# A change to a kernel

A Trainium2 kernel in raw Bass. Each change is traced through the code before it is run; then its result is given, and at the end why.

## The inputs

The reference program's inputs, by name, type and shape:

~~~text
x: float32 [32, 128, 128]
cond_1024: float32 [32, 128]
ctx_1024: float32 [32, 77, 128]
mask_BxS_bf0: bool [32, 128]
mask_BxS2_bf0: bool [32, 77]
L0_xcond_q_mu: float32 [1, 1, 128]
L0_xcond_q_logsig: float32 [1, 1, 128]
L0_xcond_lnkv_g: float32 [128]
L0_xcond_lnkv_b: float32 [128]
L0_xcond_lnq_g: float32 [128]
L0_xcond_lnq_b: float32 [128]
L0_xcond_lnm_g: float32 [128]
L0_xcond_lnm_b: float32 [128]
L0_xcond_lnp_g: float32 [128]
L0_xcond_lnp_b: float32 [128]
L0_xcond_wk: float32 [128, 128]
L0_xcond_bk: float32 [128]
L0_xcond_wv: float32 [128, 128]
L0_xcond_bv: float32 [128]
L0_xcond_wq: float32 [128, 128]
L0_xcond_bq: float32 [128]
L0_xcond_wu: float32 [128, 128]
L0_xcond_bu: float32 [128]
L0_xcond_w1: float32 [128, 128]
L0_xcond_b1: float32 [128]
L0_xcond_w2: float32 [128, 128]
L0_xcond_b2: float32 [128]
L0_ffn_Wq: float32 [128, 256]
L0_ffn_bq: float32 [256]
L0_ffn_bn_gamma: float32 [32]
L0_ffn_bn_beta: float32 [32]
L0_ffn_sub_key0: float32 [32, 16]
L0_ffn_sub_key1: float32 [32, 16]
L0_ffn_expert_down: float32 [128, 128]
L0_ffn_expert_up: float32 [128, 128]
L1_xcond_attn1_wq: float32 [128, 1024]
L1_xcond_attn1_wk: float32 [128, 1024]
L1_xcond_attn1_wv: float32 [128, 1024]
L1_xcond_attn1_wo: float32 [1024, 128]
L1_xcond_attn1_bo: float32 [128]
L1_xcond_attn2_wq: float32 [128, 1024]
L1_xcond_attn2_wk: float32 [128, 1024]
L1_xcond_attn2_wv: float32 [128, 1024]
L1_xcond_attn2_wo: float32 [1024, 128]
L1_xcond_attn2_bo: float32 [128]
L1_xcond_ff_w1: float32 [128, 1024]
L1_xcond_ff_b1: float32 [1024]
L1_xcond_ff_w2: float32 [512, 128]
L1_xcond_ff_b2: float32 [128]
L1_xcond_norm1_w: float32 [128, 256]
L1_xcond_norm1_b: float32 [256]
L1_xcond_norm2_w: float32 [128, 256]
L1_xcond_norm2_b: float32 [256]
L1_xcond_norm3_w: float32 [128, 256]
L1_xcond_norm3_b: float32 [256]
L1_ffn_W_qkv: float32 [128, 384]
L1_ffn_b_qkv: float32 [384]
L1_ffn_W_gate: float32 [128, 8]
L1_ffn_b_gate: float32 [8]
L1_ffn_W_experts: float32 [8, 128, 128]
L1_ffn_b_experts: float32 [8, 128]
L2_xcond_W: float32 [128, 128]
L2_xcond_kernel: float32 [256, 384]
L2_xcond_recurrent_kernel: float32 [128, 384]
L2_xcond_bias: float32 [384]
L2_ffn_gate_w: float32 [128, 8]
L2_ffn_gate_b: float32 [8]
L2_ffn_w1: float32 [8, 128, 512]
L2_ffn_b1: float32 [8, 512]
L2_ffn_w2: float32 [8, 512, 128]
L2_ffn_b2: float32 [8, 128]
L3_xcond_n1_w: float32 [6, 256, 128]
L3_xcond_n1_b: float32 [6, 256]
L3_xcond_n2_w: float32 [6, 256, 128]
L3_xcond_n2_b: float32 [6, 256]
L3_xcond_n3_w: float32 [6, 256, 128]
L3_xcond_n3_b: float32 [6, 256]
L3_xcond_qkv_w: float32 [6, 384, 128]
L3_xcond_so_w: float32 [6, 128, 128]
L3_xcond_cq_w: float32 [6, 128, 128]
L3_xcond_ck_w: float32 [6, 128, 128]
L3_xcond_cv_w: float32 [6, 128, 128]
L3_xcond_co_w: float32 [6, 128, 128]
L3_xcond_f1_w: float32 [6, 512, 128]
L3_xcond_f1_b: float32 [6, 512]
L3_xcond_f2_w: float32 [6, 128, 512]
L3_xcond_f2_b: float32 [6, 128]
L3_ffn_W_fc: float32 [512, 128]
L3_ffn_ln_w: float32 [512]
L3_ffn_ln_b: float32 [512]
L3_ffn_W_proj: float32 [128, 512]
~~~

## The kernel

This version passes the check below. Parts that the changes do not touch are left out, as marked.

~~~python
from contextlib import ExitStack
import numpy as np
import concourse.bass as bass
from concourse import mybir
SECTIONS = "ACDEFGHI"
F32 = mybir.dt.float32
U8 = mybir.dt.uint8
BF16 = mybir.dt.bfloat16
F16 = mybir.dt.float16
ALU = mybir.AluOpType
ACT = mybir.ActivationFunctionType
AX = mybir.AxisListType
B = 32
S = 128
D = 128
CL = 77
U = 4
NG = B // U
UC = U * CL
# ... lines 20 to 31 left out
SIGNALS = [
    "loaded", "loaded_q", "stored", "vector_step", "scalar_step", "pool_step",
    "var_ready", "rstd_ready", "z_ready", "z_scaled", "drop_ready", "zT_done", "xnT_ready",
    "scores_done", "shifted", "exp_done", "turned", "pT_ready", "pv_done", "o_normed",
    "proj_done", "proj_read", "k_done", "k_read", "v_done", "v_read", "q_done", "q_read",
    "rope_done", "spread", "o_turned", "oT_ready", "mix_done", "mix_added",
    "hid_done", "hid_ready", "ffn_done", "ffn_added", "gate_done", "gate_ready",
    "upd_done", "upd_ready", "expert_done", "expert_ready", "x_ready", "gram_done",
    "peaks_turned", "half_peaked", "shift_ready", "again_done", "o_read", "o_flipped",
    "peaks_ready", "low_ready", "masked_a", "masked_v", "saved", "table_ready", "outer_ready", "cand_ready",
    "h_high", "h_middle", "h_low", "c_high", "c_middle", "c_low", "w_high", "w_low", "den_done", "later_ready",
]
class Steps:
    def __init__(self, eng, sem):
        self.eng, self.sem, self.n = eng, sem, 0
    def __call__(self, ins):
        ins.then_inc(self.sem, 1)
        self.n += 1
        self.eng.wait_ge(self.sem, self.n)
def build(nc, dram, out):
    with ExitStack() as ctx:
        def sb(name, shape, dt=F32, scope=ctx):
            return scope.enter_context(nc.sbuf_tensor(name, shape, dt))
        sem = {name: ctx.enter_context(nc.semaphore(name)) for name in SIGNALS}
# ... lines 56 to 63 left out
        ctx_tm = ctx_rows[0:CL]
        ctxT = sb("ctxT", [D, B * CL])
        condT = sb("condT", [D, B])
        ident = sb("ident", [128, 128])
# ... lines 68 to 95 left out
        def ln_vector(dve, step, r, src, dst=None, rows=128, n=U):
# ... lines 97 to 122 left out
        def attn_tensor(pe, a, keys, q_of, k_of, v_of):
# ... lines 124 to 131 left out
            def turn(n):
                N = NU * a + n
                pe.wait_ge(sem["exp_done"], N + 1)
# ... lines 135 to 157 left out
        def attn_vector(dve, step, a, keys, o_of):
            def shift(n):
# ... lines 160 to 167 left out
                nc.vector.tensor_tensor(
                    e[:, n % 2, 0:HL * keys].rearrange("p (h k) -> p h k", h=HL), view,
                    m.unsqueeze(2).broadcast_to([128, HL, keys]), ALU.subtract).then_inc(sem["shifted"], 1)
# ... lines 171 to 185 left out
        def attn_scalar(act, a, keys, scale):
            def exponential(n):
                act.wait_ge(sem["shifted"], NU * a + n + 1)
                nc.scalar.activation(e[:, n % 2, 0:HL * keys], e[:, n % 2, 0:HL * keys], ACT.Exp,
                                     scale=scale).then_inc(sem["exp_done"], 1)
# ... lines 191 to 201 left out
        def mask_keys(eng, src, km, blocks, at):
            for m in range(QUAD):
                if eng == "vector" and m < 2:
                    nc.vector.tensor_scalar(km[:, m, at], src[:, at], blocks[:, m:m + 1], None, ALU.mult).then_inc(sem["masked_v"], 1)
                if eng == "scalar" and m >= 2:
                    nc.scalar.activation(km[:, m, at], src[:, at], ACT.Copy, scale=blocks[:, m:m + 1]).then_inc(sem["masked_a"], 1)
# ... lines 208 to 216 left out
        def small_tensor(pe, first, units, keys, q_of, km_of, vt_of, low_of, ready, ready_values, meanwhile=None, area_free=None):
            rows = lambda r: slice(ROWS * r, ROWS * (r + 1))
            def scores(u):
# ... lines 220 to 223 left out
                if N >= 2:
                    pe.wait_ge(sem["exp_done"], 2 * N - 3)
# ... lines 226 to 240 left out
            def again(u):
# ... lines 242 to 245 left out
                if N >= 1:
                    pe.wait_ge(sem["exp_done"], 2 * N)
# ... lines 248 to 256 left out
            def values(u, half):
# ... lines 258 to 260 left out
                pe.wait_ge(sem["exp_done"], 2 * N + half + 1)
                if half == 0 and N >= 1:
                    pe.wait_ge(sem["o_normed"], N)
                for c in range(2):
                    r = 2 * half + c
                    for s in range(QUAD):
                        last = nc.tensor.matmul(ps[PAD_COLS * s:PAD_COLS * (s + 1), FLAT, r * S:(r + 1) * S], vt_of(u)[0:keys, QUAD * r + s, :],
                                                e[0:keys, half, (QUAD * c + s) * S:(QUAD * c + s + 1) * S], start=True, stop=True,
                                                skip_group_check=True)
# ... lines 270 to 295 left out
        def small_vector(dve, step, first, units, keys, o_of, meanwhile=None):
# ... lines 297 to 306 left out
            def split_peaks(u):
                step(nc.vector.tensor_copy(parts[:, :, 0:QUAD], by_group(peak[:])))
                nc.vector.tensor_tensor(parts[:, :, QUAD:2 * QUAD], by_group(peak[:]), parts[:, :, 0:QUAD],
                                        ALU.subtract).then_inc(sem["peaks_ready"], 1)
            def spread_peaks(u):
                dve.wait_ge(sem["peaks_turned"], first + u + 1)
                nc.vector.tensor_tensor(shift[:], ps[:, PEAKS, 0:S].unsqueeze(1).broadcast_to([128, QUAD, S]),
                                        own_row[:].unsqueeze(2).broadcast_to([128, QUAD, S]), ALU.mult).then_inc(sem["shift_ready"], 1)
            def norm(u):
# ... lines 316 to 318 left out
                nc.vector.tensor_tensor(o_of(u).rearrange("p (h d) -> p h d", d=HD), p[:, :, 0:HD],
                                        den[:].unsqueeze(2).broadcast_to([128, NH, HD]), ALU.mult).then_inc(sem["o_normed"], 1)
# ... lines 321 to 332 left out
        def small_scalar(act, first, units, keys, low=None, meanwhile=None):
            def exponential(u, half):
# ... lines 335 to 338 left out
                nc.scalar.activation(e[0:keys, half, :], ps[0:keys, AGAIN[half]:AGAIN[half] + 2, :].rearrange("p b t -> p (b t)"), ACT.Exp,
                                     bias=low(u) if low else 0.0).then_inc(sem["exp_done"], 1)
# ... lines 341 to 360 left out
        def bias_rows(step, wide, src=None):
            n = wide.shape[1]
            raw, hi, mid, at = bias_raw[:, 0:n], bias_part[:, 0, 0:n], bias_part[:, 1, 0:n], wide[0:3, :]
# ... lines 364 to 382 left out
        with nc.Block() as block:
            @block.sync
            def _(sp):
                sp.dma_start(ident[:], dram["ident"]).then_inc(sem["loaded"], 16)
                sp.dma_start(ctx_tm, dram["ctx_1024"].rearrange("b t d -> t b d")).then_inc(sem["loaded"], 16)
# ... lines 388 to 418 left out
        def stage_slots():
            with ExitStack() as st:
# ... lines 421 to 450 left out
                with nc.Block() as block:
                    @block.sync
                    def _(sp):
                        for n in names:
                            sp.dma_start(w[n][:], dram["L0_xcond_" + n]).then_inc(sem["loaded"], 16)
                        for n in cols:
                            sp.dma_start(col[n][:], dram["L0_xcond_" + n].unsqueeze(1)).then_inc(sem["loaded"], 16)
# ... lines 458 to 481 left out
                def at(k, j):
# ... lines 483 to 485 left out
                with nc.Fori(0, NG // 2) as g2:
                    with nc.Block() as block:
                        @block.vector
                        def _(dve):
# ... lines 490 to 520 left out
                            dve.wait_ge(sem["zT_done"], at(0, 1))
# ... lines 522 to 524 left out
                            for j in range(2):
                                dve.wait_ge(sem["v_done"], at(0, j))
                                nc.vector.tensor_copy(v1s[j][:, :, 0:D], per(bank(j, 2))[0:CL]).then_inc(sem["v_read"], 1)
                            for it in range(3):
                                ln(3 * it + 2, rows_of, signal="z_ready", shared=True)
                                for j in range(2):
                                    am, attn = ams[j], attns[j]
                                    dve.wait_ge(sem["scores_done"], at(it, j))
                                    step(nc.vector.tensor_reduce(am[:], per(bank(j, 2))[0:CL], AX.X, ALU.max, negate=True))
                                    nc.vector.tensor_scalar(am[:], am[:], float(D) ** 0.5, None, ALU.mult).then_inc(sem["shifted"], 1)
                                for j in range(2):
                                    ar, attn = ars[j], attns[j]
                                    dve.wait_ge(sem["exp_done"], at(it, j))
# ... lines 538 to 541 left out
                                for j in range(2):
                                    dve.wait_ge(sem["upd_done"], at(it, j))
# ... lines 544 to 546 left out
                                    nc.vector.tensor_tensor(zns[j][:, :, 0:D].rearrange("p (b u) d -> p b u d", b=2), up[:, :, :, 0:D],
                                                            ur4.unsqueeze(3).broadcast_to([128, 2, 2, D]), ALU.mult).then_inc(sem["o_normed"], 1)
                                for j in range(2):
                                    dve.wait_ge(sem["mix_done"], at(it, j))
                                    step(add_in(j))
                                ln(3 * it + 3, rows_of, signal="z_ready", shared=True)
                                for j in range(2):
                                    dve.wait_ge(sem["ffn_done"], at(it, j))
# ... lines 555 to 564 left out
                            for j in range(2):
                                dve.wait_ge(sem["gram_done"], at(0, j))
# ... lines 567 to 575 left out
                        def _(act):
# ... lines 577 to 586 left out
                            for j in range(2):
                                act.wait_ge(sem["zT_done"], at(0, j))
                                nc.scalar.activation(cTs[j][:], ps[:, bank(j, 0), 0:UC], ACT.Identity, bias=col["lnkv_b"][:],
                                                     scale=col["lnkv_g"][:]).then_inc(sem["xnT_ready"], 1)
                            for j in range(2):
                                act.wait_ge(sem["k_done"], at(0, j))
                                nc.scalar.activation(kTs[j][:], ps[:, bank(j, 1), 0:UC], ACT.Identity, bias=col["bk"][:]).then_inc(sem["k_read"], 1)
                            for it in range(3):
                                normalise(2 * it + 1, lambda u: xss[1][:, u, :])
                                for j in range(2):
                                    act.wait_ge(sem["zT_done"], at(2 * it + 1, j))
                                    turned(j, "lnq_b", "lnq_g").then_inc(sem["xnT_ready"], 1)
                                for j in range(2):
                                    act.wait_ge(sem["q_done"], at(it, j))
                                    nc.scalar.activation(qTs[j][:], ps[:, bank(j, 1), :], ACT.Identity, bias=col["bq"][:]).then_inc(sem["q_read"], 1)
                                for j in range(2):
                                    act.wait_ge(sem["shifted"], at(it, j))
# ... lines 604 to 606 left out
                                    last.then_inc(sem["exp_done"], 1)
                                for j in range(2):
                                    act.wait_ge(sem["o_turned"], at(it, j))
                                    turned(j, "bv").then_inc(sem["oT_ready"], 1)
                                normalise(2 * it + 2, lambda u: xss[1][:, u, :])
                                for j in range(2):
                                    act.wait_ge(sem["zT_done"], at(2 * it + 2, j))
                                    turned(j, "lnm_b", "lnm_g").then_inc(sem["xnT_ready"], 1)
                                for j in range(2):
                                    act.wait_ge(sem["hid_done"], at(it, j))
                                    nc.scalar.activation(qTs[j][:], ps[:, bank(j, 1), :], ACT.Gelu, bias=col["b1"][:]).then_inc(sem["hid_ready"], 1)
                        @block.tensor
                        def _(pe):
# ... lines 620 to 633 left out
                            for j in range(2):
                                pe.wait_ge(sem["xnT_ready"], at(0, j))
# ... lines 636 to 640 left out
                            pe.wait_ge(sem["k_read"], at(0, 1))
                            pe.wait_ge(sem["v_read"], at(0, 1))
                            for it in range(3):
                                turn(2 * it + 1)
                                for j in range(2):
                                    pe.wait_ge(sem["xnT_ready"], at(2 * it + 1, j))
                                    nc.tensor.matmul(ps[:, bank(j, 1), :], w["wq"][:], xnTs[j][:], start=True, stop=True).then_inc(sem["q_done"], 1)
                                for j in range(2):
                                    pe.wait_ge(sem["q_read"], at(it, j))
# ... lines 650 to 663 left out
                                    last.then_inc(sem["o_turned"], 1)
# ... lines 665 to 668 left out
                                for j in range(2):
                                    pe.wait_ge(sem["xnT_ready"], at(2 * it + 2, j))
                                    nc.tensor.matmul(ps[:, bank(j, 1), :], w["w1"][:], xnTs[j][:], start=True, stop=True).then_inc(sem["hid_done"], 1)
                                for j in range(2):
                                    pe.wait_ge(sem["hid_ready"], at(it, j))
                                    through(j, qTs[j], "w2", b2).then_inc(sem["ffn_done"], 1)
                            for j in range(2):
                                pe.wait_ge(sem["x_ready"], at(0, j))
# ... lines 677 to 683 left out
        def stage_product_keys():
            QH, KEYS, HALF, TOP, E = 8, 32, 16, 4, D
            QD = 2 * HALF
            NQ = QH * QD
            CELLS = 2 * QH
            PAD, TAKEN = 3e38, -3e38
            with ExitStack() as st:
# ... lines 691 to 720 left out
                ex = sb("C_ex", [128, 2, CELLS, KEYS], scope=st)
# ... lines 722 to 727 left out
                with nc.Block() as block:
# ... lines 729 to 739 left out
                    def _(dve):
# ... lines 741 to 772 left out
                        nc.vector.tensor_copy(keys4[:], keys[:].rearrange("p a r -> p (a r)").unsqueeze(1).broadcast_to([KEYS, 4, QD])).then_inc(sem["z_ready"], 1)
# ... lines 774 to 776 left out
                        nc.vector.tensor_tensor(kblk[:], keysT[:].unsqueeze(1).broadcast_to([128, 8, KEYS]),
                                                blocks[:].unsqueeze(2).broadcast_to([128, 8, KEYS]), ALU.mult).then_inc(sem["table_ready"], 1)
# ... lines 779 to 808 left out
                with nc.Fori(0, NG) as g:
                    with nc.Block() as block:
                        @block.vector
                        def _(dve):
                            step = Steps(dve, sem["vector_step"])
                            ln_vector(dve, step, 0, lambda u: x_all[:, g * U + u, :]).then_inc(sem["z_ready"], 1)
                            def select(u):
# ... lines 816 to 820 left out
                                nc.vector.tensor_tensor(cand[:, b, :, 0:KEYS], ps[:, b, :].rearrange("p (c k) -> p c k", k=KEYS),
                                                        rn[:, b, :].unsqueeze(2).broadcast_to([128, CELLS, KEYS]), ALU.mult).then_inc(sem["cand_ready"], 1)
# ... lines 823 to 830 left out
                                dve.wait_ge(sem["exp_done"], u + 1)
# ... lines 832 to 840 left out
                            def weigh(u):
                                b = u % 2
                                dve.wait_ge(sem["outer_ready"], u + 1)
# ... lines 844 to 858 left out
                        def _(pool):
                            ln_pool(pool, 0)
                            for u in range(U):
# ... lines 862 to 873 left out
                                last.then_inc(sem["outer_ready"], 1)
                        @block.scalar
                        def _(act):
# ... lines 877 to 880 left out
                            for u in range(U):
# ... lines 882 to 885 left out
                                if u >= 2:
                                    act.wait_ge(sem["outer_ready"], u - 1)
                                nc.scalar.activation(ex[:, b], cand[:, b, :, 0:KEYS], ACT.Exp).then_inc(sem["exp_done"], 1)
                            act.wait_ge(sem["o_turned"], 1)
                            nc.scalar.activation(yT[:], ps[:, 5, :], ACT.Copy).then_inc(sem["oT_ready"], 1)
                        @block.tensor
                        def _(pe):
# ... lines 893 to 897 left out
                            for u in range(U):
# ... lines 899 to 905 left out
                                nc.tensor.matmul(ps[:, 2 + b, 0:NQ], z_u, wq[:], start=False, stop=True,
                                                 skip_group_check=True).then_inc(sem["scores_done"], 1)
# ... lines 908 to 910 left out
                            last.then_inc(sem["o_turned"], 1)
# ... lines 912 to 934 left out
        def stage_block():
            W, INNER, NB = D // 2, NH * D // 2, NH // 2
            with ExitStack() as st:
# ... lines 938 to 998 left out
                with nc.Fori(0, NG) as g:
                    with nc.Block() as block:
# ... lines 1001 to 1069 left out
                        def _(act):
                            for a in (1, 2, 3):
# ... lines 1072 to 1074 left out
                                for u in range(U):
                                    last = nc.scalar.activation(xnT[:, u * S:(u + 1) * S], ps[:, TURN, u * S:(u + 1) * S], ACT.Identity,
                                                                bias=gb4[:, a - 1, 1, u:u + 1], scale=gb4[:, a - 1, 0, u:u + 1])
# ... lines 1078 to 1083 left out
                            for j in range(4):
                                act.wait_ge(sem["proj_done"], 64 + 2 * j + 1)
                                nc.scalar.activation(kT[:, j, :], ps[:, (64 + 2 * j) % 4, :], ACT.Gelu, bias=b1[:, 4 + j:5 + j]).then_inc(sem["q_read"], 1)
# ... lines 1087 to 1124 left out
        def route_vector(dve, step, bank, weighted):
# ... lines 1126 to 1129 left out
            nc.vector.tensor_tensor(g8, per(bank, EXPERTS), over(gsum), ALU.subtract).then_inc(sem["cand_ready"], 1)
# ... lines 1131 to 1146 left out
        def route_scalar(act):
            act.wait_ge(sem["cand_ready"], 1)
            nc.scalar.activation(gates[:, :, 0:EXPERTS], gates[:, :, 0:EXPERTS], ACT.Exp).then_inc(sem["gate_ready"], 1)
        def stage_attn_experts():
            with ExitStack() as st:
# ... lines 1152 to 1191 left out
                with nc.Fori(0, NG) as g:
                    with nc.Block() as block:
# ... lines 1194 to 1231 left out
                        def _(act):
                            act.wait_ge(sem["zT_done"], 1)
                            nc.scalar.activation(xnT[:], ps[:, TURN, :], ACT.Copy).then_inc(sem["xnT_ready"], 1)
                            for c, t in enumerate((qr, kr)):
                                act.wait_ge(sem["q_done"], c + 1)
                                nc.scalar.activation(t[:], ps[:, TURN + 1 + c, :], ACT.Identity, bias=bqk[:, c:c + 1]).then_inc(sem["q_read"], 1)
# ... lines 1238 to 1243 left out
                        def _(dve):
# ... lines 1245 to 1252 left out
                            for u in range(U):
                                dve.wait_ge(sem["expert_done"], u + 1)
                                prod = e[:, u % 2, :].rearrange("p (e f) -> p e f", f=D)
                                nc.vector.tensor_tensor(prod, ps[:, 2 * (u % 2):2 * (u % 2) + 2, :].rearrange("p b (e f) -> p (b e) f", f=D),
                                                        chosen[:, u, :].unsqueeze(2).broadcast_to([128, EXPERTS, D]), ALU.mult).then_inc(sem["expert_ready"], 1)
# ... lines 1258 to 1271 left out
        def stage_gru():
            CH, CB = 2, B // 2
            RUN = 16
            with ExitStack() as st:
                wT = sb("F_wT", [D, D], scope=st)
                gate_w = {n: sb("F_" + n, [D, 3 * D], scope=st) for n in ("x", "c", "h")}
# ... lines 1278 to 1284 stand in the diff
                stats_b = sb("F_stats", [128, B, 6], scope=st)
                mv_b = sb("F_mv", [128, B, 2], scope=st)
                veps_b = sb("F_veps", [128, B], scope=st)
                rstd_b = sb("F_rstd", [128, B], scope=st)
                gru = sb("F_gru", [D, S, B], scope=st)
                xloc = pT[:].rearrange("p b h s -> p (b h s)")[:, 0:RUN * 3 * B].rearrange("p (t i b) -> p t i b", t=RUN, i=3)
                hp = sb("F_hp", [D, B, 3], BF16, scope=st)
                hist = sb("F_hist", [D, RUN + 1, B], scope=st)
                sT = sb("F_sT", [CL, CH, CB], scope=st)
                nm = sb("F_nm", [CB, CH], scope=st)
# ... lines 1295 to 1302 stand in the diff
                zh = sb("F_zh", [D, CH, CB], scope=st)
                zt = sb("F_zt", [D, CH, CB], scope=st)
                rt = sb("F_rt", [D, CH, CB], scope=st)
                cand = sb("F_cand", [D, CH, CB], scope=st)
                t1 = sb("F_t1", [D, CH, CB], scope=st)
                loads = [(wT[:], dram["L2_xcond_W"]), (gate_w["x"][:], dram["L2_xcond_kernel"][0:D, :]),
                         (gate_w["c"][:], dram["L2_xcond_kernel"][D:2 * D, :]), (gate_w["h"][:], dram["L2_xcond_recurrent_kernel"]),
                         (bias[:], dram["L2_xcond_bias"].rearrange("(c p) -> p c", p=D))]
                SCALE = 1024.0
                PRODUCTS = [(0, 0), (0, 1), (0, 2), (1, 0), (1, 1), (2, 0)]
                with nc.Block() as block:
                    @block.sync
# ... lines 1315 to 1320 stand in the diff
                        for b in range(B):
                            last = nc.vector.bn_stats(stats_b[:, b, :], x_all[:, b, :])
                        step(last)
                        for b in range(B):
                            last = nc.vector.bn_aggr(mv_b[:, b, :], stats_b[:, b, :])
                        step(last)
                        nc.vector.tensor_scalar(veps_b[:], mv_b[:, :, 1], LN_EPS, None, ALU.add).then_inc(sem["var_ready"], 1)
                        nc.vector.tensor_copy(hist[:, RUN, :], condT[:])
                        nc.vector.memset(ones16[:], 1.0)
                        step(split(step, condT[:], lambda i: hp[:, :, i], xnT[:, 0:B]))
                        dve.wait_ge(sem["rstd_ready"], 1)
                        def normalise(g):
                            if g >= 2:
                                dve.wait_ge(sem["zT_done"], g - 1)
                            for u in range(U):
                                b = g * U + u
                                last = nc.vector.tensor_scalar(zz[:, g % 2, u, :], x_all[:, b, :], mv_b[:, b, 0:1], rstd_b[:, b:b + 1],
                                                               ALU.subtract, ALU.mult)
# ... lines 1339 to 1341 left out
                        nc.vector.tensor_scalar(bias[:, 0:2], bias[:, 0:2], 0.5, None, ALU.mult)
                        for g in range(NG):
                            mine = slice(g * U, (g + 1) * U)
# ... lines 1345 to 1347 left out
                            rest_ = xnT[:, 0:UC].rearrange("p (u k) -> p u k", u=U)
                            step(nc.vector.tensor_copy(encW[:, 0, mine, 0:CL], per(g % 2, CL)))
                            nc.vector.tensor_tensor(rest_, per(g % 2, CL), encW[:, 0, mine, 0:CL], ALU.subtract).then_inc(sem["k_read"], 1)
                            dve.wait_ge(sem["k_read"], g + 1)
                            step(nc.vector.tensor_copy(encW[:, 1, mine, 0:CL], rest_))
                            nc.vector.tensor_tensor(encW[:, 2, mine, 0:CL], rest_, encW[:, 1, mine, 0:CL], ALU.subtract)
                        for n in ("c", "h"):
                            step(split(step, gate_w[n][:], lambda i: gate_p[n][:, i, :], xnT[:, 0:3 * D]))
                    @block.gpsimd
# ... lines 1357 to 1371 stand in the diff
                            if g >= 2:
                                pe.wait_ge(sem["k_read"], g - 1)
                            nc.tensor.matmul(ps[:, g % 2, 0:UC], wT[:], ctxT[:, g * UC:(g + 1) * UC], start=True, stop=True).then_inc(sem["k_done"], 1)
                        def turn(g):
                            if g >= 2:
                                pe.wait_ge(sem["xnT_ready"], g - 1)
                            pe.wait_ge(sem["z_ready"], g + 1)
                            for u in range(U):
                                last = nc.tensor.transpose(ps[:, 2 + g % 2, u * S:(u + 1) * S], zz[:, g % 2, u, :], ident[:])
# ... lines 1381 to 1416 left out
                with nc.Fori(0, S // RUN) as n:
                    with nc.Block() as block:
                        mine = lambda c: slice(CB * c, CB * (c + 1))
                        scored = lambda k: ps[:, 4 * (k % CH), :]
                        turned_bank = lambda k: ps[:, 4 * (k % CH) + 1, :]
                        attended_bank = lambda k: ps[:, 4 * (k % CH) + 2, :]
                        gate = lambda k, i: ps[:, 4 * (k % CH) + 3, i * CB:(i + 1) * CB]
                        @block.tensor
                        def _(pe):
                            def score(k):
                                t, c = k // CH, k % CH
                                for i, made in ((2, "h_high"), (1, "h_middle"), (0, "h_low")):
                                    if t > 0:
                                        pe.wait_ge(sem[made], k - 1)
                                    for j in range(CB):
                                        b = CB * c + j
                                        last = nc.tensor.matmul(scored(k)[:, 3 * j:3 * j + 3 - i], encW[:, i, b, :], hp[:, b, 0:3 - i],
                                                                start=(i == 2 and j == 0), stop=(i == 0), skip_group_check=True)
                                last.then_inc(sem["scores_done"], 1)
                            def of_token(k):
                                t, c = k // CH, k % CH
                                if t == 0 and c == 0:
                                    pe.wait_ge(sem["x_ready"], 1)
                                if t == EARLY and c == 0:
                                    pe.wait_ge(sem["later_ready"], 1)
                                nc.tensor.matmul(ps[:, 4 * c + 3, 0:3 * CB].rearrange("p (i b) -> p i b", i=3), ident[:], xloc[:, t, :, mine(c)],
                                                 start=True, stop=False, skip_group_check=True)
                            def of_state(k, a_s):
                                c = k % CH
                                for a, b in a_s:
                                    for i in range(3):
                                        nc.tensor.matmul(gate(k, i if i < 2 else 3), gate_p["h"][:, a, i * D:(i + 1) * D], hp[:, mine(c), b],
                                                         start=False, stop=(i == 2 and a == 2), skip_group_check=True)
                            def turn_scores(k):
                                pe.wait_ge(sem["k_read"], k + 1)
# ... lines 1452 to 1471 stand in the diff
                                for b, made in ((0, "c_high"), (1, "c_middle"), (2, "c_low")):
                                    pe.wait_ge(sem[made], k + 1)
                                    for a in range(3 - b):
                                        for i in range(3):
                                            last = nc.tensor.matmul(gate(k, i), gate_p["c"][:, a, i * D:(i + 1) * D], cvp[:, c, :, b],
                                                                    start=False, stop=(b == 2), skip_group_check=True)
# ... lines 1478 to 1490 left out
                        def _(dve):
# ... lines 1492 to 1494 left out
                            def scores(k):
                                dve.wait_ge(sem["scores_done"], k + 1)
                                nc.vector.tensor_reduce(sT[:, k % CH, :], scored(k)[0:CL, 0:3 * CB].rearrange("p (j i) -> p j i", i=3), AX.X, ALU.add).then_inc(sem["k_read"], 1)
                            def maximum(k):
                                c = k % CH
                                dve.wait_ge(sem["turned"], k + 1)
                                nc.vector.tensor_reduce(nm[:, c:c + 1], turned_bank(k)[0:CB, 0:CL], AX.X, ALU.max, negate=True).then_inc(sem["cand_ready"], 1)
# ... lines 1502 to 1511 stand in the diff
                                dve.wait_ge(sem["den_done"], k + 1)
                                step(nc.vector.tensor_reduce(den[:, c, :], turned_bank(k)[:, 256:256 + 2 * CB].rearrange("p (j i) -> p j i", i=2), AX.X, ALU.add))
                                nc.vector.reciprocal(den[:, c, :], den[:, c, :])
                            def attended(k):
                                c = k % CH
                                dve.wait_ge(sem["pv_done"], k + 1)
                                step(nc.vector.tensor_reduce(t1[:, c, :], attended_bank(k)[:, 0:2 * CB].rearrange("p (j i) -> p j i", i=2), AX.X, ALU.add))
                                nc.vector.tensor_tensor(cvp[:, c, :, 0], t1[:, c, :], den[:, c, :], ALU.mult).then_inc(sem["c_high"], 1)
                                step(nc.vector.tensor_tensor(cv[:, c, :], t1[:, c, :], den[:, c, :], ALU.mult))
                                nc.vector.tensor_tensor(left[:, c, :], cv[:, c, :], cvp[:, c, :, 0], ALU.subtract)
                                nc.vector.tensor_tensor(cvp[:, c, :, 1], cv[:, c, :], cvp[:, c, :, 0], ALU.subtract).then_inc(sem["c_middle"], 1)
                                dve.wait_ge(sem["c_middle"], k + 1)
                                nc.vector.tensor_tensor(cvp[:, c, :, 2], left[:, c, :], cvp[:, c, :, 1], ALU.subtract).then_inc(sem["c_low"], 1)
                            def candidate(k):
                                c = k % CH
# ... lines 1527 to 1529 left out
                            def blend(k):
                                t, c = k // CH, k % CH
                                nc.vector.tensor_scalar(zh[:, c, :], zt[:, c, :], 1.0, 0.5, ALU.subtract, ALU.mult)
                                step(nc.vector.scalar_tensor_tensor(out=keep[:, c, :], in0=zt[:, c, :], scalar=1.0, in1=hist[:, t, mine(c)], op0=ALU.add, op1=ALU.mult))
                            def state(k):
# ... lines 1535 to 1539 left out
                                nc.vector.scalar_tensor_tensor(out=part(0), in0=keep[:, c, :], scalar=0.5, in1=t1[:, c, :],
                                                               op0=ALU.mult, op1=ALU.subtract).then_inc(sem["h_high"], 1)
# ... lines 1542 to 1544 left out
                                nc.vector.tensor_tensor(part(1), new, part(0), ALU.subtract).then_inc(sem["h_middle"], 1)
                                dve.wait_ge(sem["h_middle"], k + 1)
                                nc.vector.tensor_tensor(part(2), left[:, c, :], part(1), ALU.subtract).then_inc(sem["h_low"], 1)
# ... lines 1548 to 1560 left out
                            dve.wait_ge(sem["h_low"], HALVES)
                            nc.vector.tensor_copy(gru[:, bass.ds(n * RUN, RUN), :], hist[:, 1:RUN + 1, :])
                        @block.gpsimd
                        def _(pool):
                            nc.gpsimd.tensor_copy(xloc[:, EARLY:RUN], tok[:, bass.ds(n * RUN + EARLY, RUN - EARLY)]).then_inc(sem["later_ready"], 1)
                        @block.scalar
                        def _(act):
# ... lines 1568 to 1574 stand in the diff
                                for i, dst in ((1, rt), (0, zt)):
                                    nc.scalar.activation(dst[:, c, :], gate(k, i), ACT.Tanh, bias=bias[:, i:i + 1],
                                                         scale=0.5).then_inc(sem["gate_ready"], 1)
                            def candidates(k):
                                c = k % CH
                                act.wait_ge(sem["hid_done"], k + 1)
                                nc.scalar.activation(cand[:, c, :], t1[:, c, :], ACT.Tanh, bias=bias[:, 2:3]).then_inc(sem["hid_ready"], 1)
# ... lines 1582 to 1603 left out
        def stage_moe():
            with ExitStack() as st:
# ... lines 1606 to 1634 left out
                with nc.Fori(0, NG) as g:
                    with nc.Block() as block:
# ... lines 1637 to 1662 left out
                        def relu_job(eng, k):
# ... lines 1664 to 1668 left out
                            if k % 2 == 0:
                                nc.scalar.activation(dst, src, ACT.Relu, bias=b1[:, x, c:c + 1]).then_inc(sem["q_read"], 1)
# ... lines 1671 to 1704 left out
        def stage_layers():
            with ExitStack() as st:
# ... lines 1707 to 1820 left out
                with nc.Fori(0, LAYERS) as l:
                    with nc.Block() as block:
# ... lines 1823 to 1845 left out
                        def _(pe):
# ... lines 1847 to 1860 left out
                            def outputs(a, p, part, m):
                                if part == 0:
# ... lines 1863 to 1868 left out
                                    last.then_inc(sem["o_turned"], 1)
# ... lines 1870 to 1933 left out
                            for g in range(NG):
                                mine = ctxT[:, g * UC:(g + 1) * UC]
# ... lines 1936 to 1978 left out
                        def _(act):
                            def affine(r, g):
                                act.wait_ge(sem["zT_done"], NG * r + g + 1)
                                for u in range(U):
                                    b = U * g + u
                                    last = nc.scalar.activation(xnT2[g % 2][:, u * S:(u + 1) * S], ps[:, 4 + g % 2, u * S:(u + 1) * S], ACT.Identity,
                                                                bias=gb[:, r, 1, b:b + 1], scale=gb[:, r, 0, b:b + 1])
                                last.then_inc(sem["xnT_ready"], 1)
                            def take_out(a, p):
                                act.wait_ge(sem["o_turned"], PAIRS * a + p + 1)
# ... lines 1989 to 2032 left out
                            for g in range(NG):
                                for c in range(4):
# ... lines 2035 to 2037 left out
                                    nc.scalar.activation(hid[:, g % 2, c, :], ps[:, c, :], ACT.Gelu, bias=f1b[:, c:c + 1]).then_inc(sem["hid_ready"], 1)
# ... lines 2039 to 2041 left out
                        def _(dve):
# ... lines 2043 to 2067 left out
                            def add_outputs(a, p):
                                dve.wait_ge(sem["mix_done"], PAIRS * a + p + 1)
                                at = slice(2 * p, 2 * p + 2)
# ... lines 2071 to 2087 left out
                            nc.vector.tensor_tensor(gb[:].rearrange("p n c b -> p (n c) b"),
                                                    ps[:, gb_bank, 0:6 * B].rearrange("p (n b) -> p n b", b=B),
                                                    nb[:].rearrange("p n c -> p (n c)").unsqueeze(2).broadcast_to([D, 6, B]), ALU.add).then_inc(sem["gate_ready"], 1)
# ... lines 2091 to 2253 left out
                sp.dma_start(out.rearrange("b t d -> t b d"), x_all[:]).then_inc(sem["stored"], 16)
                sp.wait_ge(sem["stored"], 16)
# ... lines 2256 to 2306 left out
~~~

## The check

Each version is built for the chip and then run in the instruction-level simulator with its race detector on. The run must end, and the outputs must be finite and agree with the reference within bounds. A version can fail by a data race, a semaphore race, a deadlock, NaN or inf, wrong values, a read of memory that it has not written, or a refusal by the build. The simulator fills memory that was never written with NaN and refuses most reads of bytes that still belong to an earlier tile.

## Change 1, to the kernel above

~~~diff
--- before.py
+++ after.py
@@ -1278,7 +1278,10 @@
                 gate_p = {n: sb("F_p" + n, [D, 3, 3 * D], BF16, scope=st) for n in ("c", "h")}
                 bias = sb("F_bias", [D, 3], scope=st)
                 encW = sb("F_encW", [D, 3, B, 128], BF16, scope=st)
-                ctxp = sb("F_ctxp", [CL, 3, B, D], BF16, scope=st)
+                PARTS, BOTH = 3, 2
+                FROM = PARTS * CL - 128
+                cut = sb("F_cut", [CL, 2, PARTS, U, D], BF16, scope=st)
+                stacked = sb("F_stacked", [128, BOTH, B, D], BF16, scope=st)
                 tok = sb("F_tok", [D, S, 3, B], scope=st)
                 zz = e[:, 0, :].rearrange("p (j u d) -> p j u d", j=2, u=U)
                 zzT = e[:, 1, :].rearrange("p (j n) -> p j n", j=2)
@@ -1295,8 +1298,8 @@
                 den = sb("F_den", [D, CH, CB], scope=st)
                 keep = sb("F_keep", [D, CH, CB], scope=st)
                 ones16 = sb("F_ones16", [128, 128], F16, scope=st)
-                ex = sb("F_ex", [CB, CH, CL], scope=st)
-                eT = sb("F_eT", [CL, CH, CB, 2], F16, scope=st)
+                ex = sb("F_ex", [CB, CH, PARTS * CL], scope=st)
+                eT = sb("F_eT", [128, CH, BOTH, CB, 2], F16, scope=st)
                 cv = sb("F_cv", [D, CH, CB], scope=st)
                 cvp = sb("F_cvp", [D, CH, CB, 3], BF16, scope=st)
                 left = sb("F_left", [D, CH, CB], scope=st)
@@ -1315,6 +1318,16 @@
                     def _(sp):
                         for dst, src in loads:
                             sp.dma_start(dst, src, allow_slow_non_contiguous=True).then_inc(sem["loaded"], 16)
+                        sp.wait_ge(sem["saved"], 1)
+                        for g in range(NG):
+                            mine, w = slice(g * U, (g + 1) * U), g % 2
+                            sp.wait_ge(sem["outer_ready"], g + 1)
+                            sp.dma_start(stacked[0:CL, 0, mine, :], cut[:, w, 0]).then_inc(sem["stored"], 16)
+                            sp.dma_start(stacked[CL:128, 0, mine, :], cut[0:128 - CL, w, 1]).then_inc(sem["stored"], 16)
+                            sp.dma_start(stacked[128 - FROM:128 - CL, 1, mine, :],
+                                         cut[128 - CL:CL, w, 1]).then_inc(sem["stored"], 16)
+                            sp.dma_start(stacked[128 - CL:128, 1, mine, :], cut[:, w, 2]).then_inc(sem["stored"], 16)
+                        sp.wait_ge(sem["stored"], 16 * 4 * NG)
                     @block.vector
                     def _(dve):
                         step = Steps(dve, sem["vector_step"])
@@ -1357,15 +1370,19 @@
                     def _(pool):
                         step = Steps(pool, sem["pool_step"])
                         nc.gpsimd.memset(encW[:, :, :, CL:128], 0.0)
+                        nc.gpsimd.memset(stacked[0:32, 1], 0.0).then_inc(sem["saved"], 1)
                         pool.wait_ge(sem["var_ready"], 1)
                         nc.gpsimd.tensor_tensor(rstd_b[:], veps_b[:], neghalf[:, 0:B], ALU.pow).then_inc(sem["rstd_ready"], 1)
                         for g in range(NG):
-                            mine = slice(g * U, (g + 1) * U)
+                            mine, w = slice(g * U, (g + 1) * U), g % 2
                             rest_ = xs[0:CL]
-                            step(nc.gpsimd.tensor_copy(ctxp[:, 0, mine, :], ctx_tm[:, mine, :]))
-                            step(nc.gpsimd.tensor_tensor(rest_, ctx_tm[:, mine, :], ctxp[:, 0, mine, :], ALU.subtract))
-                            step(nc.gpsimd.tensor_copy(ctxp[:, 1, mine, :], rest_))
-                            step(nc.gpsimd.tensor_tensor(ctxp[:, 2, mine, :], rest_, ctxp[:, 1, mine, :], ALU.subtract))
+                            if g >= 2:
+                                pool.wait_ge(sem["stored"], 16 * 4 * (g - 1))
+                            step(nc.gpsimd.tensor_copy(cut[:, w, 0], ctx_tm[:, mine, :]))
+                            step(nc.gpsimd.tensor_tensor(rest_, ctx_tm[:, mine, :], cut[:, w, 0], ALU.subtract))
+                            step(nc.gpsimd.tensor_copy(cut[:, w, 1], rest_))
+                            nc.gpsimd.tensor_tensor(cut[:, w, 2], rest_, cut[:, w, 1], ALU.subtract).then_inc(sem["outer_ready"], 1)
+                            pool.wait_ge(sem["outer_ready"], g + 1)
                     @block.tensor
                     def _(pe):
                         def keys(g):
@@ -1452,20 +1469,18 @@
                                 nc.tensor.transpose(turned_bank(k)[0:CB, 0:CL], sT[:, k % CH, :], ident[0:CL, 0:CL]).then_inc(sem["turned"], 1)
                             def turn_weights(k):
                                 pe.wait_ge(sem["exp_done"], k + 1)
-                                nc.tensor.transpose(turned_bank(k)[0:CL, 128:128 + CB], ex[:, k % CH, :], ident[0:CB, 0:CB]).then_inc(sem["o_turned"], 1)
+                                for m, at in enumerate((0, FROM)):
+                                    last = nc.tensor.transpose(turned_bank(k)[:, 128 + m * CB:128 + (m + 1) * CB], ex[:, k % CH, at:at + 128], ident[0:CB, 0:CB])
+                                last.then_inc(sem["o_turned"], 1)
                             def attend(k):
                                 c = k % CH
-                                for i in (2, 1, 0):
-                                    m = 2 if i < 2 else 1
-                                    if i == 2:
-                                        pe.wait_ge(sem["w_high"], k + 1)
-                                    if i == 1:
-                                        pe.wait_ge(sem["w_low"], k + 1)
-                                        nc.tensor.matmul(turned_bank(k)[:, 256:256 + 2 * CB], ones16[0:CL, :], eT[:, c].rearrange("p j i -> p (j i)"),
-                                                         start=True, stop=True, skip_group_check=True).then_inc(sem["den_done"], 1)
-                                    for j in range(CB):
-                                        last = nc.tensor.matmul(attended_bank(k)[:, 2 * j:2 * j + m], ctxp[:, i, CB * c + j, :], eT[:, c, j, 0:m],
-                                                                start=(i == 2 and j == 0), stop=(i == 0), skip_group_check=True)
+                                pe.wait_ge(sem["w_low"], k + 1)
+                                nc.tensor.matmul(turned_bank(k)[:, 256:256 + 2 * CB], ones16[0:CL, :], eT[0:CL, c, 0].rearrange("p j i -> p (j i)"),
+                                                 start=True, stop=True, skip_group_check=True).then_inc(sem["den_done"], 1)
+                                for j in range(CB):
+                                    for m in range(BOTH):
+                                        last = nc.tensor.matmul(attended_bank(k)[:, 2 * j:2 * j + 2], stacked[:, m, CB * c + j, :], eT[:, c, m, j, :],
+                                                                start=(m == 0), stop=(m == 1), skip_group_check=True)
                                 last.then_inc(sem["pv_done"], 1)
                             def late(k):
                                 c = k % CH
@@ -1502,10 +1517,10 @@
                             def turned(k):
                                 c = k % CH
                                 dve.wait_ge(sem["o_turned"], k + 1)
-                                src = turned_bank(k)[0:CL, 128:128 + CB]
-                                nc.vector.tensor_scalar(eT[:, c, :, 0], src, SCALE, None, ALU.mult).then_inc(sem["w_high"], 1)
+                                src = turned_bank(k)[:, 128:128 + BOTH * CB].rearrange("p (m j) -> p m j", m=BOTH)
+                                nc.vector.tensor_scalar(eT[:, c, :, :, 0], src, SCALE, None, ALU.mult).then_inc(sem["w_high"], 1)
                                 dve.wait_ge(sem["w_high"], k + 1)
-                                nc.vector.scalar_tensor_tensor(out=eT[:, c, :, 1], in0=src, scalar=SCALE, in1=eT[:, c, :, 0],
+                                nc.vector.scalar_tensor_tensor(out=eT[:, c, :, :, 1], in0=src, scalar=SCALE, in1=eT[:, c, :, :, 0],
                                                                op0=ALU.mult, op1=ALU.subtract).then_inc(sem["w_low"], 1)
                             def denominators(k):
                                 c = k % CH
@@ -1568,7 +1583,7 @@
                             def exponentials(k):
                                 c = k % CH
                                 act.wait_ge(sem["cand_ready"], k + 1)
-                                nc.scalar.activation(ex[:, c, :], turned_bank(k)[0:CB, 0:CL], ACT.Exp, bias=nm[:, c:c + 1]).then_inc(sem["exp_done"], 1)
+                                nc.scalar.activation(ex[:, c, :].rearrange("p (i k) -> p i k", i=PARTS), turned_bank(k)[0:CB, 0:CL].unsqueeze(1).broadcast_to([CB, PARTS, CL]), ACT.Exp, bias=nm[:, c:c + 1]).then_inc(sem["exp_done"], 1)
                             def gates(k):
                                 c = k % CH
                                 act.wait_ge(sem["gate_done"], k + 1)
~~~

### Trace

1. The diff, hunk by hunk.
 - Allocations: `ctxp` goes. `cut` [77, 2, 3, 4, 128] BF16 and `stacked` [128, 2, 32, 128] BF16 arrive, with `PARTS = 3`, `BOTH = 2`, `FROM = 103`.
 - `ex` grows to [16, 2, 231]. `eT` grows to [128, 2, 2, 16, 2] F16.
 - Sync queue: waits `saved`, then per g waits `outer_ready` and issues four SBUF-to-SBUF DMAs on `stored`, with a final wait for 512.
 - Pool: a memset of `stacked[0:32, 1]` signals `saved`. The splitting writes `cut[:, w]` behind a `stored` wait from g = 2.
 - PE: `turn_weights` makes two 128-row transposes. `attend` makes two matmuls per j and waits only on `w_low`.
 - Vector: `turned` handles both m. Scalar: `exponentials` writes three copies.

2. Row layout. The concatenation has 231 rows. Block 0 takes rows 0..127: `stacked[0:77, 0]` from part 0 and `stacked[77:128, 0]` from part 1 rows 0..50, which is 51 rows on each side. Block 1 on partition p pairs with weight column 103 + p. Part 1 rows 51..76 are rows 128..153 and belong on partitions 25..50; the code writes `stacked[25:51, 1]` from `cut[51:77, w, 1]`, 26 rows each. Part 2 covers rows 154..230, partitions 51..127, 77 rows. Rows 103..127 are already in block 0, so partitions 0..24 of block 1 must be zero. The memset writes 0..31, and partitions 25..31 are overwritten by the DMA after `sp.wait_ge(sem["saved"], 1)`. Every byte has one final writer and no row is counted twice.

3. Space. `ctxp` was 3*32*128*2 = 24576 bytes. `cut` is 6144 and `stacked` 16384, together 22528. `ex` grows from 616 to 1848 and `eT` from 128 to 256. The net is 688 bytes less.

4. Exponentials. The source [16, 77] from PSUM is broadcast to [16, 3, 77], and the destination is `ex[:, c, :]` viewed as [16, 3, 77]. Shapes agree, and ScalarE may read PSUM and write SBUF. `ex[:, c, 0:128]` and `ex[:, c, 103:231]` are both written before `exp_done` reaches k+1.

5. Transposes. Each input is [16, 128] and each output is [128, 16] at columns 128..143 and 144..159 of bank 4c+1. The denominator output begins at 256, so nothing overlaps. The scores' transpose in 0..76 has been read by exponentials before `exp_done`. Vector reads 128 partitions by 2 by 16, all written.

6. `attend`: does dropping the `w_high` wait lose an order? Vector itself waits `w_high` at k+1 before producing `w_low`, so `w_low` at k+1 implies both halves. The denominator matmul writes bank 4c+1 after Vector's last read there. `eT[0:77, c, 0]` is the single copy of the weights, so the sum is right.

7. Accumulation flags. For j = 0, m = 0 starts on columns 0..1, then m = 1 adds. For j = 1, the start clears the bank's written bits but not its data, as the Trainium skill's PSUM page states; columns 0..1 are finished by then. At j = 15 columns 30..31 close the same way. Each group opens only after the previous one closes. Bank 4c+3, with the open gate groups, is untouched. The result is the sum over all three parts with both weight halves, finite and at least as precise as before.

8. Pool's own order. At g = 0, `w = 0`: copy, subtract, copy, each through `step`, then the last subtract increments `outer_ready` to 1 and Pool waits for it. `rest_` is therefore free before g = 1 overwrites it. The sync queue reads `cut[:, 0]` only after `outer_ready` is 1, so read-after-write is ordered.

9. Slot reuse of `cut`. Question: does `pool.wait_ge(sem["stored"], 16 * 4 * (g - 1))` prove that group g-2 has been read?
 - g = 0: sync issues four DMAs on `stored`, worth 64, and does not wait for them.
 - g = 1: Pool has no `stored` wait, fills `cut[:, 1]`, and `outer_ready` becomes 2. Sync passes `sp.wait_ge(sem["outer_ready"], 2)` and issues four more, worth another 64. Eight DMAs may be in flight on one semaphore.
 - g = 2: Pool waits `stored` >= 64 and then overwrites `cut[:, 0]`. The 64 may be three DMAs of g = 0 plus one of g = 1, or a mix of engine increments.
 Nothing on the sync queue puts a `stored` wait between groups. The Trainium skill's DMA page says completion is not FIFO per issuing engine, and that two DMAs in flight sharing a semaphore can let a wait pass before the first has landed. So different increments can meet this wait.

10. The same at a middle trip and the last. At g = 4 Pool waits for 192, while group 3's DMAs may already be issued, since `outer_ready` is 4; up to 256 can be reached. At g = 7 it waits for 384 with up to 448 possible. Only the final `sp.wait_ge(sem["stored"], 512)` equals all increments issued and is unambiguous. The consequence would be `cut[:, w]` written during a pending read, a data race with the same origin; the wait itself is the ambiguous object.

11. Other semaphores. `saved`, `outer_ready` and `stored` start from zero here if cleared between blocks; those lines are left out. `outer_ready` is incremented by Pool alone, in order. There is no wait cycle: sync waits on Pool, and Pool waits on DMAs already released by its earlier counts, so no deadlock arises.

12. DMA operands. All are SBUF to SBUF, BF16 to BF16, with partitions in dim 0 and 26, 51 or 77 rows matched on both sides, on the sync queue without a cast. They are legal.

13. Weighing. Layout, space, flags and shapes hold. The one fault is the shared `stored` count with partial waits from g = 2 on, ambiguous on any schedule where group 1's DMAs are issued before Pool's wait. It would be reported as a semaphore race, with the overwritten `cut` slot as the lesser-ranked data race. A pass would need the detector to treat one queue's completions as ordered.

Verdict before the run: it fails with a semaphore race (chance of passing: 14 in 100).

### Result

The version failed with a semaphore race.

~~~text
SemaphoreRace: Pool (I-4365) waits for semaphore $102 stored >= 64, which can be met by SP (I-4105) (incremented it to 16), SP (I-4106) (incremented it to 32), SP (I-4107) (incremented it to 48), SP (I-4108) (incremented it to 64) and also by SP (I-4106) (incremented it to 32), SP (I-4107) (incremented it to 48), SP (I-4108) (incremented it to 64), SP (I-4110) (incremented it to 80): on hardware the wait may pass after either.
~~~

## Trying a fix

Step 9 found it: Pool's wait `stored` >= 64 at g = 2 accepts I-4105 to I-4108, group 0's four copies, or I-4106 to I-4108 plus I-4110 from group 1. Sync must finish each group before issuing the next, which also covers Pool's later waits.

~~~diff
--- before.py
+++ after.py
@@ -1328,5 +1328,5 @@
                                          cut[128 - CL:CL, w, 1]).then_inc(sem["stored"], 16)
                             sp.dma_start(stacked[128 - CL:128, 1, mine, :], cut[:, w, 2]).then_inc(sem["stored"], 16)
-                        sp.wait_ge(sem["stored"], 16 * 4 * NG)
+                            sp.wait_ge(sem["stored"], 16 * 4 * (g + 1))
                     @block.vector
                     def _(dve):
~~~

Group g+1's increments now follow the completion of all 64 counts of group g, so each Pool wait has one set of increments that meets it, and `cut` is read before reuse. The last trip still waits for 512. No cycle forms: group g's copies need only `outer_ready` g+1, and Pool waits two groups back. The remaining risk is a later fault hidden by this one, in the recurrent loop's transposes or accumulation; the printed counts and shapes there hold. Chance of passing: 88 in 100.

The patched version passed the check.

The run confirms that the wait inside the loop removes the semaphore race and that no further fault shows in the simulator; the patched version was not run on a chip. The patch cures the fault with more order than slot reuse needs: copies from the two `cut` slots no longer overlap. Pool can still fill one slot during the other's copies. A per-group `stored` wait on Pool before each fill could also separate the groups, but would give up that overlap. So sync need not finish each group before it issues the next, as the try has it: with one semaphore per `cut` slot, that slot's next copies are issued only after Pool's wait, and the copies from the two slots may overlap. Nor do group g's copies need only `outer_ready` g+1: they also need `saved` and, with the patch, the end of group g-1's copies. Still no cycle forms, since those rest on earlier counts alone.

## Why change 1 failed

For a wait for at least a count, an uncounted increment is harmless when it is ordered after the wait, or after the increments that the wait counted. Group 1's increments were ordered after neither. The Trainium skill's DMA page gives the reason: completion is not FIFO per issuing engine. Before the change Pool wrote `ctxp` in place, with a separate range per group: no DMA read it and no slot was reused.

A chip would be exposed too. By the page's HWDGE rule, partition counts 77, 51, 26 and 77 use 11, 3, 13 and 11 engines, so group 1 could post 5 + 13 + 3 + 5 = 26 increments before any of its data lands. Pool could then overwrite `cut[:, 0]` while it is being read. Not run.

The trace in hindsight. Step 9 decided it: it named the missing `stored` wait between groups and a mix of increments that the message then printed. Step 10's figures recount correctly: 192 against 256 at g = 4, 384 against 448 at g = 7, and 512 at the end.

The layout and space numbers of steps 2 and 3 also hold: 25 zero partitions, 26 and 51 rows, and 688 bytes saved.

Step 10's second fault, `cut[:, w]` written during a pending read, has the same origin. The patched version lacks it: when Pool's wait passes, every copy of group g-2 has landed, so its reads are over. Step 11 rested on left-out lines for the semaphores' starting values. The passing run supports the layout, flags and operands of steps 2 to 7 and 12 in the simulator only.

To carry over. When a wait for at least a count must show that certain DMAs are over, count every increment on that semaphore that can be made before the wait passes, earlier ones included. If the total exceeds the awaited value, check that the excess increments are ordered after all the counted ones; otherwise a later increment can stand in for one that the wait was meant to count.
